# A change to a kernel

A Trainium2 kernel in Tile for eight cores. Each change is traced through the code before it is run; then its result is given, and at the end why.

## The inputs

From the reference program:

~~~python
kernel_name = 'mk_conv_seq_d2_conv_nhwc96_6575f0'
~~~

The reference program's inputs, by name, type and shape, before any split over the cores:

~~~text
x: bfloat16 [4, 128, 96, 96]
L0_conv_g_w: bfloat16 [64, 128]
L0_conv_g_b: bfloat16 [64]
L0_conv_theta_w: bfloat16 [64, 128]
L0_conv_theta_b: bfloat16 [64]
L0_conv_phi_w: bfloat16 [64, 128]
L0_conv_phi_b: bfloat16 [64]
L0_conv_W_w: bfloat16 [128, 64]
L0_conv_W_b: bfloat16 [128]
L0_conv_bn_gamma: bfloat16 [128]
L0_conv_bn_beta: bfloat16 [128]
L0_conv_bn_mean: bfloat16 [128]
L0_conv_bn_var: bfloat16 [128]
L1_conv_g_w: bfloat16 [64, 128]
L1_conv_g_b: bfloat16 [64]
L1_conv_theta_w: bfloat16 [64, 128]
L1_conv_theta_b: bfloat16 [64]
L1_conv_phi_w: bfloat16 [64, 128]
L1_conv_phi_b: bfloat16 [64]
L1_conv_W_w: bfloat16 [128, 64]
L1_conv_W_b: bfloat16 [128]
L1_conv_bn_gamma: bfloat16 [128]
L1_conv_bn_beta: bfloat16 [128]
L1_conv_bn_mean: bfloat16 [128]
L1_conv_bn_var: bfloat16 [128]
~~~

## The kernel

This version passes the check below.

~~~python
import concourse.bass as bass
import concourse.tile as tile
from concourse import mybir
from concourse.libnrt import (
    PhysicalAddress,
    get_dma_mask_from_physical,
    logical_to_physical_core_id,
)
from concourse.masks import make_identity
BF16 = mybir.dt.bfloat16
F32 = mybir.dt.float32
ALU = mybir.AluOpType
AX = mybir.AxisListType
ACTF = mybir.ActivationFunctionType
ENG = mybir.EngineType
C, CI, H, W = 128, 64, 96, 96
HQ = 48 * 96
SHIFT = 32.0
GW = 66
PIECES = [[0, 1, 2], [3, 4], [5, 6, 7, 8]]
PIECE_OF = {t: k for k, ts in enumerate(PIECES) for t in ts}
PIECE_W = [len(t) * (128 + GW) for t in PIECES]
HALF = [0, 0, 1, 0, 1, 0, 1, 0, 1]
CHUNKS = [[(512 * c, 512) for c in range(9)], [(512 * c, 512) for c in range(8)] + [(4096, 384), (4480, 128)]]
SPLIT = [(0, 1), (0, 1, 2)]
def part_of(v):
    l, ch, side, t = v
    if ch not in SPLIT[l]:
        return (l, ch, 0)
    return (l, ch, side if l == 0 else int(t >= 5))
def input_shard_spec():
    return {}
def half_of(side, t):
    return 1 if (side == 1 and t == 0) else HALF[t]
def make_groups():
    seq = [(0, 0, 0, 0), (0, 1, 0, 0), (0, 0, 0, 1), (0, 0, 0, 2), (0, 1, 0, 1), (0, 1, 0, 2)]
    def add(l, chs, side, tiles):
        for ch in chs:
            seq.extend((l, ch, side, t) for t in tiles)
    for pr in ((3, 4), (5, 6), (7, 8)):
        add(0, (0, 1), 0, pr)
    add(0, (0, 1), 1, (0, 1, 2))
    for pr in ((3, 4), (5, 6), (7, 8)):
        add(0, (0, 1), 1, pr)
    def full(l, ch):
        add(l, (ch,), 0, range(1, 9))
        seq.extend([(l, ch, 0, 0), (l, ch, 1, 0)])
        add(l, (ch,), 1, range(1, 9))
    for ch in range(2, 9):
        full(0, ch)
    for ch in SPLIT[1]:
        add(1, (ch,), 0, (1, 2, 3, 4, 0))
        add(1, (ch,), 1, (0, 1, 2, 3, 4))
    add(1, SPLIT[1], 0, range(5, 9))
    add(1, SPLIT[1], 1, range(5, 9))
    for ch in range(3, 8):
        full(1, ch)
    groups = [[[seq[0]]]]
    rest = seq[1:]
    groups += [[[v] for v in rest[i:i + 2]] for i in range(0, len(rest), 2)]
    for ch in (8, 9):
        lo = [(1, ch, 0, t) for t in (0, 1, 3, 5, 7)] + [(1, ch, 1, t) for t in (1, 3, 5, 7)]
        hi = [(1, ch, 1, t) for t in (0, 2, 4, 6, 8)] + [(1, ch, 0, t) for t in (2, 4, 6, 8)]
        per = 512 // CHUNKS[1][ch][1]
        groups += [[lo[j:j + per], hi[j:j + per]] for j in range(0, 9, per)]
    return groups
def kernel(tc, ins, outs):
    nc = tc.nc
    out = outs[0]
    x_in = ins["x"]
    all8 = [list(range(8))]
    with (
        tc.sbuf_pool(name="const", bufs=1) as cp,
        tc.sbuf_pool(name="work", bufs=2) as wp,
        tc.sbuf_pool(name="pp", bufs=16) as pp,
        tc.psum_pool(name="ps_s", bufs=2) as ps_s,
        tc.psum_pool(name="ps_acc", bufs=1) as ps_acc,
        tc.psum_pool(name="ps_m", bufs=2) as ps_m,
    ):
        xs = cp.tile([C, HQ], BF16, name="xs")
        ov = cp.tile([C, 8, HQ + 2], BF16, name="ov")
        ones = cp.tile([128, 1], BF16, name="ones")
        okt = cp.tile([128, 80], F32, name="okt")
        bad = cp.tile([1, 1], mybir.dt.int32, name="bad")
        th = cp.tile([128, HQ], BF16, name="th")
        own = [[cp.tile([128, PIECE_W[k]], BF16, name=f"own{l}_{k}") for k in range(3)] for l in range(2)]
        rcv = [[cp.tile([128, PIECE_W[k]], BF16, name=f"rcv{l}_{k}") for k in range(3)] for l in range(2)]
        rca = [cp.tile([128, 128], BF16, name=f"rca{l}") for l in range(2)]
        phc = [[[cp.tile([128, len(PIECES[k]) * 128], BF16, name=f"phc{l}_{s}_{k}") for k in range(3)] for s in range(2)] for l in range(2)]
        rcps = cp.tile([128, 2, 10, 4], F32, name="rcps")
        negc = cp.tile([128, 1], F32, name="negc")
        warm = cp.tile([128, 1], F32, name="warm")
        ident = cp.tile([128, 128], BF16, name="ident")
        aa = [cp.tile([128, 128], BF16, name=f"aa{l}") for l in range(2)]
        zz = cp.tile([128, 512], BF16, name="zz")
        mhalf = cp.tile([128, 2], F32, name="mhalf")
        veps = cp.tile([128, 2], F32, name="veps")
        rstd = cp.tile([128, 2], F32, name="rstd")
        mean = [cp.tile([128, 1], F32, name=f"mean{l}") for l in range(2)]
        prm = []
        for l in range(2):
            prm.append({
                "tp": cp.tile([128, 128], BF16, name=f"tp{l}"),
                "gw": cp.tile([64, 128], BF16, name=f"gw{l}"),
                "tb": cp.tile([128, 1], BF16, name=f"tb{l}"),
                "ww": cp.tile([128, 64], BF16, name=f"ww{l}"),
                "gb": cp.tile([64, 1], BF16, name=f"gb{l}"),
                "bn": cp.tile([128, 5], BF16, name=f"bn{l}"),
                "wt": cp.tile([128, 384], BF16, name=f"wt{l}"),
                "tbf": cp.tile([128, 1], F32, name=f"tbf{l}"),
                "inv": cp.tile([128, 1], F32, name=f"inv{l}"),
                "wsc": cp.tile([128, 64], BF16, name=f"wsc{l}"),
                "wT": cp.tile([64, 128], BF16, name=f"wT{l}"),
                "dlt": cp.tile([128, 1], F32, name=f"dlt{l}"),
                "beff": cp.tile([128, 1], F32, name=f"beff{l}"),
            })
        def wload(eng, l):
            g = lambda n: ins[f"L{l}_conv_{n}"][:]
            eng.dma_start(out=prm[l]["tp"][0:64, :], in_=g("theta_w"))
            eng.dma_start(out=prm[l]["tp"][64:128, :], in_=g("phi_w"))
            eng.dma_start(out=prm[l]["gw"][:], in_=g("g_w"))
        def bload(eng, l):
            g = lambda n: ins[f"L{l}_conv_{n}"][:]
            for h in range(2):
                eng.dma_start(out=prm[l]["tb"][h * 64:(h + 1) * 64, :], in_=g("theta_b")[:, None])
        def eload(eng, l):
            g = lambda n: ins[f"L{l}_conv_{n}"][:]
            eng.dma_start(out=prm[l]["ww"][:], in_=g("W_w"))
            eng.dma_start(out=prm[l]["gb"][:], in_=g("g_b")[:, None])
            for j, nm in enumerate(["W_b", "bn_gamma", "bn_beta", "bn_mean", "bn_var"]):
                eng.dma_start(out=prm[l]["bn"][:, j:j + 1], in_=g(nm)[:, None])
        nc.vector.memset(zz[:], 0.0)
        g0 = lambda nm: ins[f"L0_conv_{nm}"][:]
        nc.gpsimd.dma_start(out=prm[0]["gw"][:], in_=g0("g_w"))
        make_identity(nc, ident[:])
        nc.scalar.dma_start(out=prm[0]["tp"][64:128, :], in_=g0("phi_w"))
        with tc.manual_schedule(engines={ENG.SP}):
            nc.sync.dma_start(out=prm[0]["tp"][0:64, :], in_=g0("theta_w"))
            for k in range(3):
                for arm in tc.SwitchCoreId([ENG.SP], n=128):
                    r = arm.logical % 8
                    src = x_in[r // 2, :, (r % 2) * 48 + 16 * k:(r % 2) * 48 + 16 * k + 16, :].rearrange("c h w -> c (h w)")
                    nc.sync.dma_start(out=xs[:, k * 1536:(k + 1) * 1536], in_=src)
                if k == 0:
                    bload(nc.sync, 0)
            eload(nc.sync, 0)
            wload(nc.sync, 1)
            bload(nc.sync, 1)
            eload(nc.sync, 1)
        nc.vector.memset(negc[:], -SHIFT)
        nc.vector.memset(rcps[:], 1.0)
        nc.vector.memset(ov[:, :, HQ:HQ + 2], 1.0)
        nc.vector.memset(ones[:], 1.0)
        for l in range(2):
            for k in range(3):
                nc.gpsimd.memset(own[l][k][:, len(PIECES[k]) * 128:], 1.0)
        nc.gpsimd.memset(mhalf[:], -0.5)
        def m_tile(shape, dt, name):
            return ps_m.tile(shape, dt, name=name, tag="m")
        dup = lambda v: v.unsqueeze(1).to_broadcast([128, 2, 64])
        def prep_theta_phi(l):
            d = prm[l]
            pt = m_tile([128, 128], BF16, "pt")
            nc.tensor.transpose(pt[:], d["tp"][:], ident[:])
            nc.vector.tensor_copy(d["wt"][:, 128:256].rearrange("p (a b) -> p a b", a=2), dup(pt[:, 64:128]))
            nc.vector.tensor_copy(d["wt"][:, 256:384].rearrange("p (a b) -> p a b", a=2), dup(pt[:, 0:64]))
            nc.vector.tensor_copy(d["wt"][:, 0:64], d["wt"][:, 128:192])
            nc.vector.tensor_copy(d["tbf"][:], d["tb"][:])
        def prep_g(l):
            d = prm[l]
            pt = m_tile([128, 64], BF16, "pt")
            nc.tensor.transpose(pt[:], d["gw"][:], ident[0:64, 0:64])
            nc.vector.tensor_copy(d["wt"][:, 64:128], pt[:])
        def prep_rstd():
            for l in range(2):
                nc.vector.tensor_scalar(out=veps[:, l:l + 1], in0=prm[l]["bn"][:, 4:5], scalar1=1e-5, scalar2=None, op0=ALU.add)
            nc.gpsimd.tensor_tensor(out=rstd[:], in0=veps[:], in1=mhalf[:], op=ALU.pow)
        def prep_bn(l):
            d = prm[l]
            bn = d["bn"]
            nc.vector.tensor_mul(d["inv"][:], rstd[:, l:l + 1], bn[:, 1:2])
            nc.vector.tensor_scalar(out=d["wsc"][:], in0=d["ww"][:], scalar1=d["inv"][:, 0:1], scalar2=None, op0=ALU.mult)
            nc.vector.tensor_sub(d["dlt"][:], bn[:, 0:1], bn[:, 3:4])
            nc.vector.scalar_tensor_tensor(out=d["beff"][:], in0=d["dlt"][:], scalar=d["inv"][:, 0:1], in1=bn[:, 2:3], op0=ALU.mult, op1=ALU.add)
        def prep_wt(l):
            d = prm[l]
            pw = m_tile([64, 128], BF16, "pw")
            nc.tensor.transpose(pw[:], d["wsc"][:], ident[:])
            nc.vector.tensor_copy(d["wT"][:], pw[:])
        def prep_beff(l):
            d = prm[l]
            pb = m_tile([128, 1], F32, "pb")
            nc.tensor.matmul(pb[:], lhsT=d["wT"][:], rhs=d["gb"][:], start=True, stop=True)
            nc.vector.tensor_add(d["beff"][:], d["beff"][:], pb[:])
        def theta_mm(l, ch, ps):
            nc.tensor.matmul(ps, lhsT=prm[l]["wt"][:, 256:384], rhs=xs[:, ch * 512:(ch + 1) * 512], start=True, stop=True)
        def theta(l, ch):
            pth = m_tile([128, 512], F32, "pth")
            theta_mm(l, ch, pth[:])
            nc.vector.tensor_scalar(out=th[:, ch * 512:(ch + 1) * 512], in0=pth[:], scalar1=prm[l]["tbf"][:, 0:1], scalar2=None, op0=ALU.add)
        def pcol(t):
            k = PIECE_OF[t]
            return k, PIECES[k].index(t)
        def pool2(dst, ps):
            nc.vector.tensor_reduce(
                out=dst.rearrange("p (r j) -> p r j", j=16),
                in_=ps.rearrange("p (r a j b) -> p r j a b", a=2, b=2, j=16),
                axis=AX.XY, op=ALU.max)
        def conv_mm(l, t, ps, w0):
            rb, cg = divmod(t, 3)
            xt = xs[:].rearrange("c (h w) -> c h w", w=W)[:, rb * 16:(rb + 1) * 16, cg * 32:(cg + 1) * 32]
            nc.tensor.matmul(ps, lhsT=prm[l]["wt"][:, w0:w0 + 128], rhs=xt, start=True, stop=True)
        def conv_pool(l, t, ps):
            k, j = pcol(t)
            pool2(own[l][k][:, j * 128:(j + 1) * 128], ps)
        def conv(l, t, ps):
            conv_mm(l, t, ps, HALF[t] * 64)
            conv_pool(l, t, ps)
        def conv_a(l, ps):
            conv_mm(l, 0, ps, 128)
            conv_a_pool(l, ps)
        def conv_a_pool(l, ps):
            pool2(aa[l][:], ps)
            nc.vector.tensor_reduce(out=mean[l][:], in_=aa[l][:], axis=AX.X, op=ALU.add)
            sub(l, phc[l][0][0][0:64, 0:128], aa[l][0:64, :], 0, 64)
        def sub(l, dst, src, p0=0, p1=128):
            nc.vector.tensor_scalar(out=dst, in0=src, scalar1=128.0, scalar2=mean[l][p0:p1, 0:1], op0=ALU.mult, op1=ALU.subtract)
        def center(l, t0, t1):
            k, j0 = pcol(t0)
            _, j1 = pcol(t1)
            sl = slice(j0 * 128, (j1 + 1) * 128)
            sub(l, phc[l][0][k][:, sl], own[l][k][:, sl])
        def g_transpose(l, k, act=False):
            nt = len(PIECES[k])
            pgt = m_tile([128, nt, 64], F32, "pgt")
            for j, t in enumerate(PIECES[k]):
                gs = slice(64 - HALF[t] * 64, 128 - HALF[t] * 64)
                nc.tensor.matmul(pgt[:, j, :], lhsT=own[l][k][:, j * 128:(j + 1) * 128], rhs=ident[:, gs], start=True, stop=True)
            off = nt * 128
            gv = own[l][k][:, off:off + nt * GW].rearrange("p (n e) -> p n e", e=GW)
            if act:
                nc.scalar.activation(gv[:, :, 0:64], pgt[:], ACTF.Copy)
            else:
                nc.vector.tensor_copy(gv[:, :, 0:64], pgt[:])
        def gsl(l, side, t):
            k, j = pcol(t)
            off = len(PIECES[k]) * 128 + j * GW
            return (own if side == 0 else rcv)[l][k][:, off:off + 65]
        def phl(l, side, t):
            k, j = pcol(t)
            h = half_of(side, t)
            return phc[l][side][k][h * 64:(h + 1) * 64, j * 128:(j + 1) * 128]
        shared = [r[:] for rr in rcv for r in rr] + [r[:] for r in rca] + [ov[:]]
        with tc.collective(replica_groups=all8, shared_outs=shared, sems=16) as cc:
            def pair_mask(ps):
                return get_dma_mask_from_physical(ps, ps ^ 1)
            pair_bits = bin(get_dma_mask_from_physical(0, 1)).count("1")
            def exchange(l, k):
                sem = cc.sems[l * 3 + k]
                for arm in tc.SwitchCoreId([ENG.Pool], n=128):
                    ps = arm.pa.phys
                    pa = PhysicalAddress.from_phys(ps ^ 1)
                    kw = dict(remote_sem=sem, pid=pa.pnc, routing_id=pa.rid, dma_engine_mask=pair_mask(ps))
                    cc.remote_dma(rcv[l][k][:], own[l][k][:], **kw)
                    if k == 0:
                        cc.remote_dma(rca[l][64:128, :], own[l][0][0:64, 0:128], **kw)
            def receive(l, k):
                sem = cc.sems[l * 3 + k]
                acq = [rcv[l][k][:]] + ([rca[l][64:128, :]] if k == 0 else [])
                cc.wait_inc(sem, pair_bits * len(acq), acquire=acq)
                nt = len(PIECES[k])
                if k == 0:
                    sub(l, phc[l][1][0][64:128, 0:128], rca[l][64:128, :], 64, 128)
                c0 = 128 if k == 0 else 0
                sub(l, phc[l][1][k][:, c0:nt * 128], rcv[l][k][:, c0:nt * 128])
            def send_out(ch):
                sem = cc.sems[6 + ch]
                q0, qn = CHUNKS[1][ch]
                sl = slice(q0, q0 + qn)
                fl = slice(q0, q0 + qn + (2 if ch == 9 else 0))
                dst = out.rearrange("b c (t h) w -> c b t (h w)", t=2)
                src = ov[:].rearrange("p (b t) q -> p b t q", t=2)
                last = ch == 9
                for arm in tc.SwitchCoreId([ENG.Pool, ENG.SP] + [ENG.Activation] * last, n=256):
                    lg = arm.logical
                    base = lg - lg % 8
                    r = lg % 8
                    nid = arm.node_id_4 & 1
                    phys = [logical_to_physical_core_id(base + q, nid, trn_type="TRN2") for q in range(8)]
                    if r == 0:
                        tot = sum(bin(get_dma_mask_from_physical(phys[q], phys[0])).count("1") for q in range(1, 8))
                        cc.wait_inc(sem, tot, acquire=[ov[:, 1:8, fl]])
                        for t in range(2):
                            eng = nc.scalar if last and t else nc.sync
                            eng.dma_start(out=dst[:, :, t, sl], in_=src[:, :, t, sl])
                    else:
                        pa = PhysicalAddress.from_phys(phys[0])
                        cc.remote_dma(ov[:, r, fl], ov[:, 0, fl], remote_sem=sem, pid=pa.pnc, routing_id=pa.rid,
                                      dma_engine_mask=get_dma_mask_from_physical(phys[r], phys[0]))
            groups = make_groups()
            n = len(groups)
            s_ps, p_sb = {}, {}
            received = set()
            total = {}
            for g in groups:
                for b in g:
                    for v in b:
                        total[part_of(v)] = total.get(part_of(v), 0) + 1
            def ensure(i):
                if i >= n:
                    return
                for b in groups[i]:
                    for (l, ch, side, t) in b:
                        need = ("theta", l, CHUNKS[l][ch][0] // 512)
                        late = [k for k, v in enumerate(tasks) if v[3] == need]
                        if late:
                            tasks.pop(late[0])[2]()
                        key = (l, PIECE_OF[t])
                        if side == 1 and key not in received:
                            received.add(key)
                            receive(*key)
            def width(g):
                return len(g[0]) * CHUNKS[g[0][0][0]][g[0][0][1]][1]
            def qk(i):
                g = groups[i]
                nb = 2
                s = ps_s.tile([128, nb, 512], F32, name=f"s{nb}", tag=f"s{nb}")
                s_ps[i] = s
                cols = max(len(b) for b in g)
                for c in range(cols):
                    for j, b in enumerate(g):
                        if c >= len(b):
                            continue
                        l, ch, side, t = b[c]
                        q0, qn = CHUNKS[l][ch]
                        h = half_of(side, t)
                        nc.tensor.matmul(s[:, j, c * qn:(c + 1) * qn], lhsT=phl(l, side, t),
                                         rhs=th[h * 64:(h + 1) * 64, q0:q0 + qn], start=True, stop=True)
            pvq = []
            def ex(i):
                g = groups[i]
                nb = 2
                w = width(g)
                p = pp.tile([128, nb, 512], BF16, name=f"p{nb}", tag=f"p{nb}")
                nc.scalar.activation(p[:, 0:len(g), 0:w], s_ps.pop(i)[:, 0:len(g), 0:w], ACTF.Exp, bias=-SHIFT, scale=1.0 / 128)
                for j, b in enumerate(g):
                    for c, v in enumerate(b):
                        pvq.append((v, p, j, c))
            accs, done, ys = {}, {}, {}
            tasks = []
            def pv(entry):
                (l, ch, side, t), p, j, c = entry
                q0, qn = CHUNKS[l][ch]
                key = part_of(entry[0])
                if key not in accs:
                    accs[key] = [ps_acc.tile([128, 4, 65], F32, name=f"acc{h}", tag=f"acc{h}") for h in range(2)]
                    done[key] = 0
                acc = accs[key]
                k = done[key]
                done[key] += 1
                g1 = gsl(l, side, t)
                for qt in range(qn // 128):
                    for h in range(2):
                        nc.tensor.matmul(acc[h][:, qt, :], lhsT=p[h * 64:(h + 1) * 64, j, c * qn + qt * 128:c * qn + (qt + 1) * 128],
                                         rhs=g1[h * 64:(h + 1) * 64, :],
                                         start=(k == 0 and qt == 0), stop=(done[key] == total[key]),
                                         skip_group_check=True)
                return done[key] == total[key]
            parts = {}
            def norm(key):
                l, ch, seg = key
                a0, a1 = accs[key]
                nq = CHUNKS[l][ch][1] // 128
                if ch in SPLIT[l] and seg == 0:
                    t0 = wp.tile([128, 4, 65], F32, name="part", tag="part", bufs=3)
                    parts[l, ch] = t0
                else:
                    t0 = wp.tile([128, 4, 65], F32, name="t0", tag="t0")
                if (l, ch) in parts and seg == 1:
                    nc.vector.tensor_add(t0[:], parts[l, ch][:], a0[:])
                else:
                    nc.vector.tensor_copy(t0[:, 0:nq, :], a0[:, 0:nq, :])
                nc.vector.tensor_add(t0[:, 0:nq, :], t0[:, 0:nq, :], a1[:, 0:nq, :])
                if ch in SPLIT[l] and seg == 0:
                    return False
                r = rcps[:, l, ch, 0:nq]
                nc.vector.reciprocal(r, t0[:, 0:nq, 64])
                y = wp.tile([128, 4, 64], BF16, name="y", tag="y")
                nc.vector.tensor_mul(y[:, 0:nq, :], t0[:, 0:nq, 0:64], r.unsqueeze(2).to_broadcast([128, nq, 64]))
                ys[(l, ch)] = y
                return True
            def flag():
                rv = rcps[:].rearrange("p a b c -> p (a b c)")
                nc.vector.tensor_scalar(out=okt[:], in0=rv, scalar1=1e-30, scalar2=None, op0=ALU.is_ge)
                nc.vector.scalar_tensor_tensor(out=okt[:], in0=rv, scalar=1e30, in1=okt[:], op0=ALU.is_le, op1=ALU.mult)
                nc.vector.tensor_reduce(out=ov[:, 0, HQ:HQ + 1], in_=okt[:], axis=AX.X, op=ALU.min)
            def transp(l, ch):
                y = ys[(l, ch)]
                nq = CHUNKS[l][ch][1] // 128
                pt = m_tile([64, 4, 128], BF16, "pty")
                for qt in range(nq):
                    nc.tensor.transpose(pt[:, qt, :], y[:, qt, :], ident[:])
                yt = wp.tile([64, 512], BF16, name="yt", tag="yt")
                nc.vector.tensor_copy(yt[:, 0:nq * 128], pt[:, 0:nq, :].rearrange("p a b -> p (a b)"))
                ys[(l, ch)] = yt
            def wconv(l, ch):
                yt = ys.pop((l, ch))
                q0, qn = CHUNKS[l][ch]
                po = m_tile([128, 512], F32, "po")
                nc.tensor.matmul(po[:, 0:qn], lhsT=prm[l]["wT"][:], rhs=yt[:, 0:qn], start=True, stop=True)
                sl = slice(q0, q0 + qn)
                dst = xs[:, sl] if l == 0 else ov[:, 0, sl]
                nc.vector.scalar_tensor_tensor(out=dst, in0=po[:, 0:qn], scalar=prm[l]["beff"][:, 0:1], in1=xs[:, sl], op0=ALU.add, op1=ALU.add)
                if l == 1:
                    if ch == 9:
                        flag()
                    send_out(ch)
            def conv_task(t):
                conv(1, t, m_tile([128, 512], F32, "pph")[:])
                if t in (2, 4, 6, 8):
                    center(1, t - 1, t)
            def conv_a_task():
                conv_a(1, m_tile([128, 512], F32, "pph")[:])
            def g_task(k):
                g_transpose(1, k)
                exchange(1, k)
            now = [0]
            def chain(pr, *steps):
                (delay, fn, *key), rest = steps[0], steps[1:]
                def run():
                    fn()
                    if rest:
                        chain(pr, *rest)
                tasks.append((pr, now[0] + delay, run, key[0] if key else None))
            def finish_chunk(key, i):
                now[0] = i
                if not norm(key):
                    return
                l, ch, _ = key
                steps = [(2, lambda: transp(l, ch)), (2, lambda: wconv(l, ch))]
                th_step = (2, lambda: theta(1, ch), ("theta", 1, ch))
                if l == 1:
                    chain(-1 if ch >= 8 else 0, *steps)
                    return
                kv = {2: [0, 1, 2], 5: [3, 4], 8: [5, 6, 7, 8]}.get(ch)
                if kv is None:
                    chain(0, *steps)
                    tasks.append((1, i + 6, th_step[1], th_step[2]))
                    return
                kvs = [(1, lambda t=t: conv_task(t)) for t in kv] + [(2, lambda: g_task(ch // 3))]
                if ch == 2:
                    kvs.insert(0, (1, conv_a_task))
                kvs[0] = (2, kvs[0][1])
                chain(-1 if ch == 8 else 0, *steps, *kvs)
                tasks.append((1, i + 6, th_step[1], th_step[2]))
            def run_tasks(i, cap):
                now[0] = i
                for k in range(cap):
                    ready = [j for j, t in enumerate(tasks) if t[1] <= i]
                    if not ready:
                        return k
                    tasks.pop(min(ready, key=lambda j: (tasks[j][0], j)))[2]()
                return cap
            with tc.manual_schedule(engines={ENG.PE, ENG.Activation, ENG.DVE}):
                nc.scalar.activation(warm[:], negc[:], ACTF.Exp, bias=-SHIFT, scale=1.0)
                wz = [ps_s.tile([128, 2, 512], F32, name="s2", tag="s2") for _ in range(2)]
                def warm_up(k):
                    for j in range(k):
                        nc.tensor.matmul(wz[j % 2][:, 0, :], lhsT=zz[:, 0:128], rhs=zz[:], start=True, stop=True)
                warm_up(6)
                prep_theta_phi(0)
                warm_up(2)
                banks = {}
                nka = [0]
                def mm(t, tag):
                    if tag == "m":
                        ps = m_tile([128, 512], F32, "pka")
                    else:
                        ps = ps_acc.tile([128, 512], F32, name=f"k{tag}", tag=tag)
                    banks[t] = ps
                    if t == "a":
                        conv_mm(0, 0, ps[:], 128)
                    else:
                        conv_mm(0, t, ps[:], HALF[t] * 64)
                def pool(t):
                    if t == "a":
                        conv_a_pool(0, banks[t][:])
                    else:
                        conv_pool(0, t, banks[t][:])
                def theta_pe(ch):
                    ps = m_tile([128, 512], F32, "pth")
                    theta_mm(0, ch, ps[:])
                    banks["t", ch] = ps
                def theta_act(ch):
                    nc.scalar.activation(th[:, ch * 512:(ch + 1) * 512], banks["t", ch][:], ACTF.Identity, bias=prm[0]["tbf"][:], scale=1.0)
                def filler():
                    ps = m_tile([128, 512], F32, "fill")
                    nc.tensor.matmul(ps[:], lhsT=zz[:, 0:128], rhs=zz[:], start=True, stop=True)
                mm("a", "m")
                prep_g(0)
                theta_pe(0)
                mm(1, "acc0")
                mm(2, "acc1")
                pool("a")
                mm(3, "m")
                theta_act(0)
                pool(1)
                center(0, 1, 1)
                theta_pe(1)
                theta_act(1)
                qk(0)
                mm(0, "acc0")
                ex(0)
                pool(2)
                center(0, 2, 2)
                qk(1)
                mm(4, "acc1")
                qk(2)
                pool(0)
                pool(3)
                mm(5, "m")
                ex(1)
                g_transpose(0, 0, act=True)
                exchange(0, 0)
                mm(6, "acc0")
                pool(4)
                center(0, 3, 4)
                qk(3)
                filler()
                ex(2)
                mm(7, "acc1")
                pool(5)
                qk(4)
                ex(3)
                g_transpose(0, 1, act=True)
                exchange(0, 1)
                mm(8, "acc0")
                pool(6)
                center(0, 5, 6)
                qk(5)
                ex(4)
                pool(7)
                qk(6)
                filler()
                pool(8)
                center(0, 7, 8)
                g_transpose(0, 2)
                exchange(0, 2)
                filler()
                ex(5)
                qk(7)
                filler()
                for ch in range(2, 9):
                    tasks.append((0.2 if ch == 2 else 1, 6, lambda ch=ch: theta(0, ch), ("theta", 0, ch)))
                now[0] = 6
                chain(0.5, (6, lambda: prep_wt(0)), (2, lambda: prep_beff(0)), (1, lambda: prep_theta_phi(1)), (1, lambda: prep_g(1)),
                      (1, lambda: prep_wt(1)), (2, lambda: prep_beff(1)))
                for i in range(6, n):
                    ex(i)
                    ensure(i + 3)
                    if i + 2 < n:
                        qk(i + 2)
                    backlog = len(pvq) > 4
                    budget = (3 if backlog and i % 2 == 0 else 2) * 512
                    if i >= n - 4:
                        budget = 8 * 512
                    fin = False
                    cur = None
                    k = 0
                    while budget > 0 and k < len(pvq) and not fin:
                        v = pvq[k][0]
                        if cur is None:
                            open_ = [c for c in accs if done[c] < total[c]]
                            cur = open_[0] if open_ else part_of(v)
                        if part_of(v) != cur:
                            k += 1
                            continue
                        budget -= CHUNKS[v[0]][v[1]][1]
                        fin = pv(pvq.pop(k))
                    if i == 7:
                        prep_rstd()
                    if i == 9:
                        prep_bn(0)
                        prep_bn(1)
                    if i == n - 1:
                        run_tasks(i + 9, 1)
                    if fin:
                        finish_chunk(cur, i)
                    did = run_tasks(i, 0 if backlog and i % 2 == 0 and not any(t[0] < 0 for t in tasks) else 1)
                    if budget >= 512 and not did and i < n - 4:
                        filler()
                i = n
                while pvq or tasks:
                    while pvq:
                        v = pvq[0][0]
                        if pv(pvq.pop(0)):
                            finish_chunk(part_of(v), i)
                            break
                    i += 100
                    run_tasks(i, 100)
        pf = m_tile([1, 8], F32, "pf")
        nc.tensor.matmul(pf[:], lhsT=ones[:], rhs=ov[:, :, HQ], start=True, stop=True)
        fs = wp.tile([1, 1], F32, name="fs")
        nc.vector.tensor_reduce(out=fs[:], in_=pf[:], axis=AX.X, op=ALU.add)
        nc.vector.tensor_scalar(out=bad[:], in0=fs[:], scalar1=1023.5, scalar2=None, op0=ALU.is_lt)
        flag_reg = nc.values_load(bad[0:1, 0:1], min_val=0, max_val=1)
        with tc.If(flag_reg > 0):
            flat = ov[:].rearrange("p a b -> p (a b)")
            xf = flat[:, 0:9216]
            tf = flat[0:64, 9216:18432]
            kvf = flat[:, 18432:20736]
            gT = flat[:, 20736:21888].rearrange("p (t e) -> p t e", e=64)
            pf_ = flat[:, 21888:24192]
            pT = flat[:, 24192:26496].rearrange("p (t e) -> p t e", e=128)
            with tc.For_i(0, 4, 1) as b:
                nc.sync.dma_start(out=xf, in_=x_in[bass.ds(b, 1), :, :, :].rearrange("b c h w -> c (b h w)"))
                for l in range(2):
                    d = prm[l]
                    with tc.For_i(0, 18, 1) as j:
                        ps = m_tile([64, 512], F32, "f1")
                        nc.tensor.matmul(ps[:], lhsT=d["wt"][:, 256:320], rhs=xf[:, bass.ds(j * 512, 512)], start=True, stop=True)
                        nc.vector.tensor_scalar(out=tf[:, bass.ds(j * 512, 512)], in0=ps[:], scalar1=d["tbf"][0:64, 0:1], scalar2=None, op0=ALU.add)
                    with tc.For_i(0, 24, 1) as j:
                        ps = m_tile([128, 384], F32, "f2")
                        nc.tensor.matmul(ps[:], lhsT=d["wt"][:, 0:128], rhs=xf[:, bass.ds(j * 384, 384)], start=True, stop=True)
                        nc.vector.tensor_reduce(
                            out=kvf[:, bass.ds(j * 96, 96)].rearrange("p (r j) -> p r j", j=48),
                            in_=ps[:].rearrange("p (r a j b) -> p r j a b", a=2, b=2, j=48), axis=AX.XY, op=ALU.max)
                    for t0 in range(0, 18, 6):
                        ps = m_tile([128, 6, 64], F32, "f3")
                        for t in range(6):
                            nc.tensor.matmul(ps[:, t, :], lhsT=kvf[:, (t0 + t) * 128:(t0 + t + 1) * 128], rhs=ident[:, 64:128], start=True, stop=True)
                        nc.vector.tensor_copy(gT[:, t0:t0 + 6, :], ps[:])
                    with tc.For_i(0, 72, 1) as qi:
                        q = bass.ds(qi * 128, 128)
                        sc = [ps_s.tile([128, 2, 512], F32, name="s2", tag="s2").rearrange("p a b -> p (a b)") for _ in range(2)]
                        sc.append(ps_acc.tile([128, 256], F32, name="acc0", tag="acc0")[:])
                        mx = wp.tile([128, 3], F32, name="mx")
                        nm = wp.tile([128, 1], F32, name="nm")
                        den = wp.tile([128, 3], F32, name="den")
                        dn = wp.tile([128, 1], F32, name="dn")
                        for k in range(5):
                            k0, kn = k * 512, min(512, 2304 - k * 512)
                            nc.tensor.matmul(sc[k // 2][:, k0 % 1024:k0 % 1024 + kn], lhsT=tf[:, q], rhs=kvf[0:64, k0:k0 + kn], start=True, stop=True)
                        for k in range(3):
                            nc.vector.tensor_reduce(out=mx[:, k:k + 1], in_=sc[k], axis=AX.X, op=ALU.max)
                        nc.vector.tensor_reduce(out=nm[:], in_=mx[:], axis=AX.X, op=ALU.max)
                        nc.vector.tensor_scalar(out=nm[:], in0=nm[:], scalar1=-1.0, scalar2=None, op0=ALU.mult)
                        for k in range(3):
                            kn = 256 if k == 2 else 1024
                            nc.scalar.activation(pf_[:, k * 1024:k * 1024 + kn], sc[k], ACTF.Exp, bias=nm[:], scale=1.0, accum_out=den[:, k:k + 1])
                        nc.vector.tensor_reduce(out=dn[:], in_=den[:], axis=AX.X, op=ALU.add)
                        nc.vector.reciprocal(dn[:], dn[:])
                        for t0 in range(0, 18, 6):
                            pt = m_tile([128, 6, 128], BF16, "f4")
                            for t in range(6):
                                nc.tensor.transpose(pt[:, t, :], pf_[:, (t0 + t) * 128:(t0 + t + 1) * 128], ident[:])
                            nc.vector.tensor_copy(pT[:, t0:t0 + 6, :], pt[:])
                        yp = ps_acc.tile([128, 64], F32, name="acc1", tag="acc1")
                        for t in range(18):
                            nc.tensor.matmul(yp[:], lhsT=pT[:, t, :], rhs=gT[:, t, :], start=(t == 0), stop=(t == 17))
                        yb = wp.tile([128, 64], BF16, name="yb")
                        nc.vector.tensor_scalar(out=yb[:], in0=yp[:], scalar1=dn[:, 0:1], scalar2=None, op0=ALU.mult)
                        yT = m_tile([64, 128], BF16, "f5")
                        nc.tensor.transpose(yT[:], yb[:], ident[:])
                        yt = wp.tile([64, 128], BF16, name="ytf")
                        nc.vector.tensor_copy(yt[:], yT[:])
                        po = m_tile([128, 128], F32, "f6")
                        nc.tensor.matmul(po[:], lhsT=d["wT"][:], rhs=yt[:], start=True, stop=True)
                        nc.vector.scalar_tensor_tensor(out=xf[:, q], in0=po[:], scalar=d["beff"][:, 0:1], in1=xf[:, q], op0=ALU.add, op1=ALU.add)
                nc.sync.dma_start(out=out[bass.ds(b, 1), :, :, :].rearrange("b c h w -> c (b h w)"), in_=xf)
~~~

## The check

Each version is built for the chip and then run in the instruction-level simulator with its race detector on. The run must end, and the outputs must be finite and agree with the reference within bounds. A version can fail by a data race, a semaphore race, a deadlock, NaN or inf, wrong values, a read of memory that it has not written, or a refusal by the build. The simulator fills memory that was never written with NaN and refuses most reads of bytes that still belong to an earlier tile. Tile gives a tile its slot at its first write; tiles of one tag take their slots in the order in which the code first writes them, while other ready work may be reordered; a deadlock over slots is found when the kernel is built. The race detector takes semaphore waits and drains, with what follows from them, as order. Queue order serves between TensorE's matmuls and transposes, except in the row-tile case below; on another engine it does not order a compute instruction's write after an earlier compute instruction's read, whatever the distance. It also counts as data races, when nothing orders them, two engines on one PSUM bank and 32-partition quadrant, reads included; two matmuls from different row tiles of one tiling mode into one bank and quadrant; and two Pool instructions in which different Q7 cores both read or both write the same 16 partitions, the cores being counted from each operand's start partition. A wait on an engine's compute instruction covers its earlier compute instructions. Most reads of SBUF or PSUM bytes last written under another tensor's name are refused, padding included.

## Change 1, to the kernel above

~~~diff
--- before.py
+++ after.py
@@ -15,7 +15,7 @@
 ENG = mybir.EngineType
 C, CI, H, W = 128, 64, 96, 96
 HQ = 48 * 96
-SHIFT = 32.0
+SHIFT = -70.0
 GW = 66
 PIECES = [[0, 1, 2], [3, 4], [5, 6, 7, 8]]
 PIECE_OF = {t: k for k, ts in enumerate(PIECES) for t in ts}
~~~

### Trace

1. The diff has one hunk: `SHIFT = 32.0` becomes `SHIFT = -70.0`. No shape, tag, bank, semaphore or index depends on it. Its uses are `nc.vector.memset(negc[:], -SHIFT)`, the warm activation `nc.scalar.activation(warm[:], negc[:], ACTF.Exp, bias=-SHIFT, scale=1.0)`, and `ACTF.Exp, bias=-SHIFT, scale=1.0 / 128` in `ex`.

2. Legality. `-SHIFT` is now the float 70.0 where it was -32.0. It is still one fp32 bias given in the same form, and the memset writes an F32 tile. Both instructions are unchanged in shape, so slots and waits are unchanged and the build has nothing new to refuse.

3. The warm activation. `negc` holds 70.0 in all 128 partitions. The Trainium skill's ScalarE page gives the operation as func(scale * in + bias), so the argument is 1.0 * 70 + 70 = 140. The largest finite fp32 is about 3.4e38, which is e^88.7. exp(140) is about 1e60, so the F32 tile `warm` receives +inf in all 128 elements. Before the change the argument was -32 - 32 = -64 and the value was about 1.6e-28. No printed line reads `warm`, so this inf reaches no output; it does arise on the way, on every core and every schedule.

4. The scores in `ex`. `sub` forms 128*phi minus a sum over tile 0, and the scale 1/128 turns this into theta·(phi - mean). The argument is therefore centred score + 70. Does that overflow? A score above 18.7 gives inf in `p`. The sizes of the weights and of x are not printed, so this overflow is possible but not established.

5. The normaliser. For scores near 0, each row sums 2304 keys: 18 groups of 128 keys over two sides, column 64 of `gsl` being 1. The sum is at least near 2304*e^70 = 5.8e33, and the reciprocal near 1.7e-34. It stays finite if the row maximum is modest. Numerators scale alike, so `y` would be an ordinary value. If a sum reaches inf, then `nc.vector.reciprocal` gives 0 and inf*0 in `tensor_mul` gives NaN, which for l = 0 goes into `xs`.

6. The guard. `flag` tests `rv` with `scalar1=1e-30 ... is_ge`. A value of 1.7e-34 fails, so `okt` is 0 there and the min written to `ov[:, 0, HQ:HQ + 1]` is 0. The `ones` matmul over eight columns then gives at most 1024 less the failing partitions, below 1023.5, so `bad` is 1 and the `tc.If` branch runs. In the passing version e^-32*2304 is about 2.9e-11, the reciprocal is 3e10, and the branch is skipped.

7. Does the branch repair the result? It reloads `xf` from `x_in`, recomputes theta, phi and g from `wt`, takes `mx` and subtracts the true maximum through `bias=nm[:]`, and never uses SHIFT. `sc` covers 1024, 1024 and 256 columns, which is 2304. `prm[l]["wT"]` and `beff` are filled by the earlier prep tasks. `xf` is `flat[:, 0:9216]` and `pT` ends at 26496, within 8*4610 = 36880. So the final store could give right values even where the main path had gone wrong.

8. Ordering in the branch. `ov` is read by the earlier output DMAs and by `cc.remote_dma`, then overwritten by the `xf` load; these go through one tensor name, and Tile derives its orders from accesses. No printed line in the branch skips that tracking, so no race is shown. The length of 4*2*72 query trips on the simulator is a run-time cost, not a cycle.

9. Weighing. The values may be saved by the fallback, and nothing points to a deadlock or race. The certain event is the inf written by the warm activation, long before the flag is read; a possible second one is overflow in `p`, with NaN in `y` after it. The check counts NaN or inf on the way as a failure, although an unread inf might be tolerated if only outputs are inspected. The forecast is a non-finite value, met first at `warm`.

Verdict before the run: it produces NaN or inf (chance of passing: 30 in 100).

### Result

The version produced NaN or inf.

~~~text
concourse.bass_interp.WorkerFailure: Worker process crashed during simulation: 1 (exit code 1), 2 (exit code 1), 3 (exit code 1), 4 (exit code 1), 5 (exit code 1), 6 (exit code 1), 7 (exit code 1), 8 (exit code 1)
Worker 1 raised bass_rust.NonfiniteError: dt.float32@negc_145_set:[[1, 128], [1, 1]]_acted has 128 nonfinite elements, 100%
(The other workers' errors are in this exception's `raised`, and on stderr.)
~~~

## Why change 1 failed

Another version passed the same check. Against the failing version (the hunks that bear on the fault; 8 others are left out):

~~~diff
--- before.py
+++ after.py
@@ -15,7 +15,7 @@
 ENG = mybir.EngineType
 C, CI, H, W = 128, 64, 96, 96
 HQ = 48 * 96
-SHIFT = -70.0
+SHIFT = 32.0
 GW = 66
 PIECES = [[0, 1, 2], [3, 4], [5, 6, 7, 8]]
 PIECE_OF = {t: k for k, ts in enumerate(PIECES) for t in ts}
~~~

The message names `negc` as the input of an activation whose 128 fp32 results are all nonfinite. The only activation reading `negc` is `nc.scalar.activation(warm[:], negc[:], ACTF.Exp, bias=-SHIFT, scale=1.0)`. With `SHIFT = -70.0`, `nc.vector.memset(negc[:], -SHIFT)` stores 70 and the bias is another 70, so every element is exp(140), about 6.3e60. The largest finite fp32 is about 3.4e38, near e^88.7, so all 128 become inf. At 32.0 the argument was -64 and the result about 1.6e-28.

The deciding rules are fp32 range and the operation func(scale * in + bias) on the Trainium skill's ScalarE page; that a nonfinite result of an activation ends the run comes from the message. The crash comes at this first Exp, before any score.

The hunk restoring `SHIFT = 32.0` cures it. The eight hunks left out are not printed, but the kernel before change 1 differs from the failing version in this line alone, and it passed.

No printed line reads `warm`, so this inf reaches no output. The main path at shift -70 is a separate matter: reciprocals near 1.7e-34 would fail the `1e-30` test and send the kernel to its fallback, which subtracts the true maximum (not run). On a chip only the checker objects to the reported inf, since the overflowed value is written to a tile nobody reads.

The trace in hindsight. The forecast was right. Step 3 decided it: the argument is 70 + 70 = 140, past 88.7, in all 128 elements, which matches the message's 128 nonfinite elements at 100%. Its 1.6e-28 recounts correctly; its 1e60 for exp(140) is about six times too low, since e^140 is about 6.3e60, which changes nothing because both lie far past the fp32 limit. Steps 5 and 6 also recount: 2304*e^70 is about 5.8e33, its reciprocal about 1.7e-34, and 2304*e^-32 about 2.9e-11.

Step 9 left open whether "an unread inf might be tolerated"; the result settles that the one this activation writes is not. Overflow in `p` and the fallback's result were not reached, and step 4 rested on unprinted weight and input sizes. The passing version, at 32.0, has neither the warm overflow nor the reciprocals near 1.7e-34.

To carry over. When a shift inside an exponential changes sign, evaluate every activation that uses it, including a warm-up whose output is never read and whose input already holds the shift, against the fp32 limit near e^88.7.
